# A change to a kernel

A Trainium2 kernel in Tile. Each change is traced through the code before it is run; then its result is given, and at the end why.

## The reference

~~~python
import numpy as np
import jax
import jax.numpy as jnp
def _softmax(x, axis=-1):
    return jax.nn.softmax(x, axis=axis)
def _gelu(x):
    return jax.nn.gelu(x, approximate=True)
def _silu(x):
    return jax.nn.silu(x)
def _sigmoid(x):
    return jax.nn.sigmoid(x)
def _layernorm(x, axis=-1, eps=1e-05):
    m = jnp.mean(x, axis=axis, keepdims=True)
    v = jnp.var(x, axis=axis, keepdims=True)
    return (x - m) / jnp.sqrt(v + eps)
def _scatter_add(tgt, idx, src, axis=0):
    return tgt.at[idx].add(src)
def _segment_sum(src, seg, n):
    return jax.ops.segment_sum(src, seg, n)
kernel_name = 'mk_prb_d1_jaxref_r4_628b53'
def setup_inputs(seed: int=0):
    np.random.seed(seed)
    _w = jnp.asarray
    def _L0_attn_setup():
        import jax, jax.numpy as jnp
        import numpy as np
        import math
        E = 512
        H = 16
        D = E // H
        def _alibi_slopes(n):
            def pow2_slopes(n):
                start = 2 ** (-2 ** (-(math.log2(n) - 3)))
                return [start * start ** i for i in range(n)]
            if math.log2(n).is_integer():
                return pow2_slopes(n)
            c = 2 ** math.floor(math.log2(n))
            return pow2_slopes(c) + _alibi_slopes(2 * c)[::2][:n - c]
        def _alibi_bias(seq_len):
            slopes = jnp.asarray(_alibi_slopes(H), dtype=jnp.float32)
            pos = jnp.arange(seq_len)
            rel = jnp.abs(pos[None, :] - pos[:, None]).astype(jnp.float32)
            return -slopes[:, None, None] * rel[None, :, :]
        key = jax.random.key(seed)
        ks = jax.random.split(key, 5)
        B, S = (2, 512)
        scale = 1.0 / math.sqrt(E)
        x = jax.random.normal(ks[0], (B, S, E), dtype=jnp.float32)
        Wq = jax.random.normal(ks[1], (E, E), dtype=jnp.float32) * scale
        Wk = jax.random.normal(ks[2], (E, E), dtype=jnp.float32) * scale
        Wv = jax.random.normal(ks[3], (E, E), dtype=jnp.float32) * scale
        Wo = jax.random.normal(ks[4], (E, E), dtype=jnp.float32) * scale
        z = jnp.zeros((E,), dtype=jnp.float32)
        return {'x': x, 'Wq': Wq, 'bq': z, 'Wk': Wk, 'bk': z, 'Wv': Wv, 'bv': z, 'Wo': Wo, 'bo': z}
    _L0_attn_in = _L0_attn_setup()
    def _L0_ffn_setup():
        import jax, jax.numpy as jnp
        import numpy as np
        TOP_K = 2
        key = jax.random.key(seed)
        k1, k2, k3, k4 = jax.random.split(key, 4)
        B, S, H, I, E = (2, 256, 512, 352, 8)
        hidden_states = jax.random.normal(k1, (B, S, H), dtype=jnp.float32)
        gate_w = jax.random.normal(k2, (E, H), dtype=jnp.float32) * (1.0 / np.sqrt(H))
        w1 = jax.random.normal(k3, (E, 2 * I, H), dtype=jnp.float32) * (1.0 / np.sqrt(H))
        w2 = jax.random.normal(k4, (E, H, I), dtype=jnp.float32) * (1.0 / np.sqrt(I))
        return {'hidden_states': hidden_states, 'gate_w': gate_w, 'w1': w1, 'w2': w2}
    _L0_ffn_in = _L0_ffn_setup()
    _d = {'L0_attn_x': _L0_attn_in['x'], 'L0_attn_Wq': _L0_attn_in['Wq'], 'L0_attn_bq': _L0_attn_in['bq'], 'L0_attn_Wk': _L0_attn_in['Wk'], 'L0_attn_bk': _L0_attn_in['bk'], 'L0_attn_Wv': _L0_attn_in['Wv'], 'L0_attn_bv': _L0_attn_in['bv'], 'L0_attn_Wo': _L0_attn_in['Wo'], 'L0_attn_bo': _L0_attn_in['bo'], 'L0_ffn_gate_w': _L0_ffn_in['gate_w'], 'L0_ffn_w1': _L0_ffn_in['w1'], 'L0_ffn_w2': _L0_ffn_in['w2']}
    _x0 = _d['L0_attn_x']
    _d['L0_attn_x'] = jax.random.normal(jax.random.fold_in(jax.random.key(seed), 1), (4, 1024, 512), dtype=_x0.dtype)
    del _x0
    return _d
def reference(L0_attn_x, L0_attn_Wq, L0_attn_bq, L0_attn_Wk, L0_attn_bk, L0_attn_Wv, L0_attn_bv, L0_attn_Wo, L0_attn_bo, L0_ffn_gate_w, L0_ffn_w1, L0_ffn_w2):
    def _L0_attn_ref(x, Wq, bq, Wk, bk, Wv, bv, Wo, bo):
        import jax, jax.numpy as jnp
        import numpy as np
        import math
        E = 512
        H = 16
        D = E // H
        def _alibi_slopes(n):
            def pow2_slopes(n):
                start = 2 ** (-2 ** (-(math.log2(n) - 3)))
                return [start * start ** i for i in range(n)]
            if math.log2(n).is_integer():
                return pow2_slopes(n)
            c = 2 ** math.floor(math.log2(n))
            return pow2_slopes(c) + _alibi_slopes(2 * c)[::2][:n - c]
        def _alibi_bias(seq_len):
            slopes = jnp.asarray(_alibi_slopes(H), dtype=jnp.float32)
            pos = jnp.arange(seq_len)
            rel = jnp.abs(pos[None, :] - pos[:, None]).astype(jnp.float32)
            return -slopes[:, None, None] * rel[None, :, :]
        B, S, _ = x.shape
        def proj(W, b):
            return (x @ W.T + b).reshape(B, S, H, D).transpose(0, 2, 1, 3)
        q = proj(Wq, bq)
        k = proj(Wk, bk)
        v = proj(Wv, bv)
        scores = jnp.einsum('bhqd,bhkd->bhqk', q, k) / math.sqrt(D)
        causal = jnp.triu(jnp.ones((S, S), dtype=bool), k=1)
        scores = jnp.where(causal[None, None], -jnp.inf, scores)
        scores = scores + _alibi_bias(S)[None]
        probs = jax.nn.softmax(scores, axis=-1)
        out = jnp.einsum('bhqk,bhkd->bhqd', probs, v)
        out = out.transpose(0, 2, 1, 3).reshape(B, S, E)
        return out @ Wo.T + bo
    def _L0_ffn_ref(hidden_states, gate_w, w1, w2):
        import jax, jax.numpy as jnp
        import numpy as np
        TOP_K = 2
        B, S, H = hidden_states.shape
        E = gate_w.shape[0]
        T = B * S
        x = hidden_states.reshape(T, H)
        logits = jnp.einsum('th,eh->te', x, gate_w)
        probs = jax.nn.softmax(logits, axis=-1)
        topw, sel = jax.lax.top_k(probs, TOP_K)
        topw = topw / jnp.sum(topw, axis=-1, keepdims=True)
        combine = jnp.zeros((T, E), dtype=x.dtype).at[jnp.arange(T)[:, None], sel].add(topw)
        gate_up = jnp.einsum('th,eoh->eto', x, w1)
        g, u = jnp.split(gate_up, 2, axis=-1)
        act = jax.nn.silu(g) * u
        expert_out = jnp.einsum('eti,ehi->eth', act, w2)
        out = jnp.einsum('eth,te->th', expert_out, combine)
        return out.reshape(B, S, H)
    x = L0_attn_x
    xn = _layernorm(x, axis=-1)
    x = x + _L0_attn_ref(xn, L0_attn_Wq, L0_attn_bq, L0_attn_Wk, L0_attn_bk, L0_attn_Wv, L0_attn_bv, L0_attn_Wo, L0_attn_bo) + _L0_ffn_ref(xn, L0_ffn_gate_w, L0_ffn_w1, L0_ffn_w2)
    return x
_drawn_inputs = setup_inputs
def setup_inputs(seed=0):
    import zlib
    import numpy as np
    out = dict(_drawn_inputs(seed))
    spreads = {'L0_attn_bq': (0.0, 0.389),
     'L0_attn_bk': (0.0, 0.8),
     'L0_attn_bv': (0.0, 0.1),
     'L0_attn_bo': (0.0, 0.1)}
    factors = {}
    for name, (base, spread) in spreads.items():
        noise = np.random.default_rng([zlib.crc32(name.encode()), seed]).standard_normal(out[name].shape)
        drawn = base * np.exp(spread * noise) if base else spread * noise
        out[name] = jnp.asarray(drawn.astype(out[name].dtype))
    for name, factor in factors.items():
        out[name] = (out[name] * factor).astype(out[name].dtype)
    return out
~~~

## The kernel

This version passes the check below. Parts that the changes do not touch are left out, as marked.

~~~python
import math
from contextlib import ExitStack
import concourse.bass as bass
import concourse.tile as tile
from concourse import mybir
from concourse.masks import make_identity
from concourse._compat import with_exitstack
F32 = mybir.dt.float32
BF16 = mybir.dt.bfloat16
U32 = mybir.dt.uint32
AF = mybir.ActivationFunctionType
ALU = mybir.AluOpType
PSUM = bass.MemoryType.PSUM
P = 128
EPS = 1e-5
MASKED = 1e30
HUGE = 3e38
def alibi_slopes(n):
    start = 2 ** (-(2 ** (-(math.log2(n) - 3))))
    return [start * start**i for i in range(n)]
@with_exitstack
def kernel_body(
# ... lines 23 to 38 left out
):
    nc = tc.nc
    T, E = x.shape
    S = T // B
    H = 16
    D = E // H
    HC = P // D
    NC = E // P
    NT = T // P
    ST = S // P
    QB = 512
    NQ = S // QB
    QT = QB // P
    NE = gateT.shape[1]
    FI = w2T.shape[1]
    slopes = alibi_slopes(H)
    const = ctx.enter_context(tc.tile_pool(name="const", bufs=1))
    dram = ctx.enter_context(tc.tile_pool(name="dram", bufs=1, space=bass.MemoryType.DRAM))
    LG = 4
    xn_d = [dram.tile([P, NC, LG * P], F32, name=f"xn_d{g}") for g in range(NT // LG)]
    xr_d = dram.tile([T, E], F32, name="xr_d")
    o_d = [dram.tile([P, NC, QB], F32, name=f"o_d{g}") for g in range(NT // QT)]
    ident = const.tile([P, P], F32, tag="ident", name="ident")
    identb = const.tile([P, P], BF16, tag="identb", name="identb")
    TOP = 2
    BLK = P
    HALF = BLK // 2
    PURE = T * TOP // BLK - (NE - 1)
    NBLK = PURE + (2 * (NE - 1) + NE) // 2
    ys_d = dram.tile([NBLK * BLK, E], F32, name="ys_d")
    slot = const.tile([P, TOP, NT], U32, tag="slot", name="slot")
    share = const.tile([P, NT, TOP], F32, tag="share", name="share")
    token = const.tile([P, NBLK], U32, tag="token", name="token")
    eid = const.tile([P, PURE + 2 * (NBLK - PURE)], U32, tag="eid", name="eid")
    ident = const.tile([P, P], F32, tag="ident", name="ident")
    identb = const.tile([P, P], BF16, tag="identb", name="identb")
    eps = const.tile([P, 1], F32, tag="eps", name="eps")
# ... lines 76 to 78 left out
    bq_sb = const.tile([P, NC], F32, tag="bq", name="bq_sb")
    bk_sb = const.tile([P, NC], F32, tag="bk", name="bk_sb")
    bv_sb = const.tile([P, NC], F32, tag="bv", name="bv_sb")
    bo_sb = const.tile([P, E], F32, tag="bo", name="bo_sb")
    def load_consts():
        nc.sync.dma_start(bq_sb, bq.rearrange("(c p) -> p c", p=P))
        nc.sync.dma_start(bk_sb, bk.rearrange("(c p) -> p c", p=P))
        nc.sync.dma_start(bv_sb, bv.rearrange("(c p) -> p c", p=P))
        nc.sync.dma_start(bo_sb, bo.partition_broadcast(P))
    qscale = const.tile([P, NC], F32, tag="qscale", name="qscale")
    def set_qscale():
        for h in range(H):
            p0 = (h % HC) * D
            nc.gpsimd.memset(
                qscale[p0 : p0 + D, h // HC : h // HC + 1], -1.0 / (math.sqrt(D) * slopes[h])
            )
    with ExitStack() as actx:
        wp = actx.enter_context(tc.tile_pool(name="wp", bufs=1))
        qkv = actx.enter_context(tc.tile_pool(name="qkv", bufs=1))
        sp = actx.enter_context(tc.tile_pool(name="sp", bufs=2))
        hctx = ExitStack()
        banks = {
            "ring": hctx.enter_context(tc.tile_pool(name="ps_h", bufs=7, space=PSUM)),
            "routing": hctx.enter_context(tc.tile_pool(name="ps_r", bufs=1, space=PSUM)),
        }
        def bank(shape, dtype, name):
            return banks["ring"].tile(shape, dtype, tag="s", name=name)
        INV = 3 + P // D
        NK = ST
        def set_attention():
            rel = wp.tile([P, S], F32, tag="rel", name="rel")
# ... lines 110 to 125 left out
            place = wp.tile([P, NK], F32, tag="place", name="place")
# ... lines 127 to 133 left out
            slope_sb = wp.tile([P, H], F32, tag="slope", name="slope_sb")
            kbias = wp.tile([P, H, NK], F32, tag="kbias", name="kbias")
# ... lines 136 to 138 left out
            qplace = wp.tile([P, QT, HC], F32, tag="qplace", name="qplace")
# ... lines 140 to 146 left out
            quarter = wp.tile([P, P], BF16, tag="quarter", name="quarter")
            nc.gpsimd.memset(quarter, 1.0)
            ones_b = wp.tile([P, P], BF16, tag="ones_b", name="ones_b")
# ... lines 150 to 163 left out
            pick_inv = wp.tile([P, P], BF16, tag="pick_inv", name="pick_inv")
# ... lines 165 to 169 left out
            for k in range(2):
                t3 = wp.tile([P, QT, HC, D], BF16, tag=f"terms{k}", name=f"terms{k}")
# ... lines 172 to 176 left out
        wv_sb = wp.tile([P, NC, E], F32, tag="wv", name="wv_sb")
        wo_sb = wp.tile([P, NC, E], F32, tag="wo", name="wo_sb")
        def load_wv():
            nc.sync.dma_start(wv_sb, wvT.rearrange("(i p) o -> p i o", p=P))
        def load_wo():
            nc.sync.dma_start(wo_sb, woT.rearrange("(i p) o -> p i o", p=P))
        every_row = wp.tile([P, NC, P], F32, tag="bv_rows", name="bv_rows")
        def project_bias():
            ps = bank([P, E], F32, name="pbv")
            for c in range(NC):
                nc.tensor.matmul(
                    ps,
                    lhsT=every_row[:, c, :],
                    rhs=wo_sb[:, c, :],
                    start=(c == 0),
                    stop=(c == NC - 1),
                )
            return ps
        units = [(b, c) for b in range(B) for c in range(NC)]
        xnT, qs, ks, vs, oTs, mTs = {}, {}, {}, {}, {}, {}
        lctx = ExitStack()
        ln = lctx.enter_context(tc.tile_pool(name="ln", bufs=2))
        def once(name, shape, dtype=F32):
            return ln.tile(shape, dtype, tag=name, name=name, bufs=1)
        def after_norm(name, shape, dtype=F32):
            return ln.tile(shape, dtype, tag="xg", name=name, bufs=XG)
        gate_sb = once("gate", [P, NC, D])
        nc.gpsimd.memset(gate_sb, 0.0)
        def load_gate():
            nc.sync.dma_start(gate_sb[:, :, :NE], gateT.rearrange("(c p) n -> p c n", p=P))
        top = const.tile([P, NT, 8], F32, tag="top8", name="top8")
# ... lines 208 to 213 left out
        NP = NT // 2
        XG, XZ = 5, 6
        def pair_rows(d, p):
            return d[2 * p * P : 2 * (p + 1) * P, :].rearrange("(n p) e -> p n e", p=P)
        def load_pair(p, split=()):
            if XG <= p < XG + XZ:
                t = sp.tile([P, S], F32, tag="z", name=f"xz{p}", bufs=XZ)
                t = t.rearrange("p (n e) -> p n e", n=2)
            else:
                t = ln.tile([P, 2, E], F32, tag="xg", name=f"xg{p}", bufs=XG)
# ... lines 224 to 230 left out
        def xt(t):
            return pairs[t // 2][:, t % 2, :]
        def norm_stats(g):
            mv = ln.tile([P, LG, 2], F32, tag="mv", name=f"mv{g}")
            for n in range(LG):
                stats = ln.tile([P, 6], F32, tag="stats", name=f"stats{g}_{n}")
                nc.vector.bn_stats(stats, xt(g * LG + n))
                nc.vector.bn_aggr(mv[:, n, :], stats)
            rstd = ln.tile([P, LG, 1], F32, tag="rstd", name=f"rstd{g}")
            mvs[g], rstds[g] = mv, rstd
        def norm_root(g):
            nc.scalar.activation(rstds[g], mvs[g][:, :, 1:2], AF.Sqrt, bias=eps)
        def norm_rows(g):
            mv, rstd = mvs.pop(g), rstds.pop(g)
            nc.vector.reciprocal(rstd, rstd)
            shift = ln.tile([P, 1], F32, tag="shift", name=f"shift{g}")
# ... lines 247 to 258 left out
        def norm_first():
            mv = ln.tile([P, LG, 2], F32, tag="mv", name="mv0")
            rstd = ln.tile([P, LG, 1], F32, tag="rstd", name="rstd0")
            def stats_(n):
                stats = ln.tile([P, 6], F32, tag="stats", name=f"stats0_{n}")
                nc.vector.bn_stats(stats, xt(n))
                nc.vector.bn_aggr(mv[:, n, :], stats)
                nc.scalar.activation(rstd[:, n, :], mv[:, n, 1:2], AF.Sqrt, bias=eps)
            def rows(n):
                r, m = rstd[:, n, :], mv[:, n, 0:1]
                nc.vector.reciprocal(r, r)
                if n % 2 == 0:
                    nc.vector.tensor_scalar(xt(n), xt(n), m, r, ALU.subtract, ALU.mult)
                    return
                shift = ln.tile([P, 1], F32, tag="shift", name=f"shift0_{n}")
                nc.vector.scalar_tensor_tensor(shift, m, -1.0, r, ALU.mult, ALU.mult)
                nc.scalar.activation(xt(n), xt(n), AF.Identity, bias=shift, scale=r)
# ... lines 276 to 280 left out
        def norm_turn(g):
            b, s = g // NQ, g % NQ
            if b == 0:
                xT = qkv.tile([P, NC, QB], F32, tag="xnT", name=f"xnT_{b}_{s}", bufs=2)
                xnT[b, s] = xT
            else:
                xT = ln.tile([P, NC, QB], F32, tag="xT", name=f"xT{g}", bufs=2)
# ... lines 288 to 299 left out
        def norm_gate(g):
# ... lines 301 to 313 left out
            lgT = ln.tile([P, LG * P], F32, tag="lgT", name=f"lgT{g}", bufs=1)
            nc.scalar.copy(lgT, plg)
            lgTs[g] = lgT
        def norm_top(g):
# ... lines 318 to 327 left out
            logits = ln.tile([P, LG, NE], F32, tag="logits", name=f"logits{g}")
# ... lines 329 to 333 left out
        NB = T // BLK
        def set_route():
            def ramp(name, n, step=1, channel=0):
                t = once(name, [P, n])
                nc.gpsimd.iota(
                    t,
                    pattern=[[step, n]],
                    base=0,
                    channel_multiplier=channel,
                    allow_small_or_imprecise_dtypes=True,
                )
                return t
# ... lines 346 to 369 left out
        psum = banks["routing"].tile([P, QB], F32, tag="o", name="routing")
        COLS = NBLK
# ... lines 372 to 377 left out
        def norm_pick(g):
            ts = slice(g * LG, (g + 1) * LG)
            idf = ln.tile([P, LG, TOP], F32, tag="idf", name=f"idf{g}")
# ... lines 381 to 393 left out
        def norm_rank(g):
            ts = slice(g * LG, (g + 1) * LG)
            for w, of in ((before, picked), (every, ahead_)):
                nc.tensor.matmul(
                    p_rank[:, ts, :].rearrange("p t e -> p (t e)"),
                    lhsT=w,
                    rhs=of[:, ts, :].rearrange("p t e -> p (t e)"),
                    start=(w is before),
                    stop=(w is every),
                    skip_group_check=True,
                )
        def count_pairs():
            nc.tensor.matmul(
                p_count, lhsT=every, rhs=ahead_[:, NT, :], start=True, stop=True, skip_group_check=True
            )
        def route():
            def prefix(src, n, name):
                d, k = 1, 0
                while d < n:
                    dst = once(f"{name}{k % 2}", list(src.shape))
                    nc.vector.tensor_copy(dst[..., :d], src[..., :d])
                    nc.vector.tensor_tensor(dst[..., d:], src[..., d:], src[..., : n - d], ALU.add)
                    src, d, k = dst, 2 * d, k + 1
                return src
            def small(name, n=NE):
                return once(name, [P, n])
# ... lines 420 to 455 left out
            def every_tile(v):
                return v.unsqueeze(1).to_broadcast([P, NT, NE])
# ... lines 458 to 476 left out
            NH = 2 * (NBLK - PURE)
# ... lines 478 to 495 left out
            CH = 8
            made = []
            def fill_table():
                t0, place_, both = made.pop(0)
                for k in range(TOP * CH):
                    nc.tensor.matmul(
                        ptab,
                        lhsT=place_[:, k // CH, k % CH, :],
                        rhs=both[:, k // CH, k % CH].rearrange("p v c -> p (v c)"),
                        start=(t0 == 0 and k == 0),
                        stop=(t0 + CH == NT and k == TOP * CH - 1),
                        skip_group_check=True,
                    )
            for t0 in range(0, NT, CH):
# ... lines 510 to 517 left out
                both = ln.tile([P, TOP, CH, 2, COLS], BF16, tag="xT", name=f"both{t0}", bufs=2)
# ... lines 519 to 548 left out
            ex = const.tile([P, NT, 1], F32, tag="ex", name="ex")
# ... lines 550 to 554 left out
        def load_x(b):
            for s in range(NQ):
                t = qkv.tile([P, NC, QB], F32, tag="xnT", name=f"xnT_{b}_{s}", bufs=2)
                nc.sync.dma_start(t, xn_d[b * NQ + s])
                xnT[b, s] = t
        wqks = {}
        def load_wqk(name, b, c):
            if (name, b, c) in wqks:
                return
            t = wp.tile([P, NC, P], F32, tag="wqk", name=f"w{name}_{b}_{c}", bufs=3)
            w = (wqT if name == "q" else wkT)[:, c * P : (c + 1) * P]
            nc.sync.dma_start(t, w.rearrange("(i p) o -> p i o", p=P))
            wqks[name, b, c] = t
        def qk_pieces(b, c):
# ... lines 569 to 573 left out
            def piece(which, s):
                ps = bank([P, QB], F32, name=f"p{which}_{b}_{c}_{s}")
                for i in range(NC):
                    nc.tensor.matmul(
                        ps,
                        lhsT=ws[which][:, i, :],
                        rhs=xnT[b, s][:, i, :],
                        start=(i == 0),
                        stop=(i == NC - 1),
                    )
                dst = qkv.tile([P, QB], F32, tag=which, name=f"{which}_{b}_{c}_{s}", bufs=5)
                if which == "q" and c < 2 and b == 0:
                    nc.scalar.activation(
                        dst,
                        ps,
                        AF.Identity,
                        bias=bqs[:, c : c + 1],
                        scale=qscale[:, c : c + 1],
                    )
                    qs[b, c, s] = dst
                elif which == "q":
                    nc.vector.tensor_scalar(
                        dst, ps, bq_sb[:, c : c + 1], qscale[:, c : c + 1], ALU.add, ALU.mult
                    )
                    qs[b, c, s] = dst
                else:
                    nc.scalar.activation(dst, ps, AF.Identity, bias=bk_sb[:, c : c + 1])
                    ks[b, c, s] = dst
            return [lambda w=w, s=s: piece(w, s) for s in range(NQ) for w in "qk"]
        def v_pieces(b):
            def piece(t):
                ps = bank([P, E], F32, name=f"pv_{b}_{t}")
                for i in range(NC):
                    nc.tensor.matmul(
                        ps,
                        lhsT=xnT[b, t // QT][:, i, (t % QT) * P : (t % QT + 1) * P],
                        rhs=wv_sb[:, i, :],
                        start=(i == 0),
                        stop=(i == NC - 1),
                    )
                v = qkv.tile([P, E], F32, tag="v", name=f"v_{b}_{t}", bufs=12)
                if b == 0:
                    nc.scalar.copy(v, ps)
                else:
                    nc.vector.tensor_copy(v, ps)
                vs[b, t] = v
            return [lambda t=t: piece(t) for t in range(ST)]
        FCH = [(f, min(P, FI - f)) for f in range(0, FI, P)]
        NF = len(FCH)
        w1r = w1T.rearrange("n (c p) f -> n p c f", p=P)
        NH_F = FI // P
        EH = E // 2
        def expert_pieces():
# ... lines 627 to 633 left out
            def mixed(k):
                return k >= PURE
            def w1_tile(name):
                return phase["ex"].tile([P, 2, FI], F32, tag="w1", name=f"w1_{name}", bufs=6)
            def w2_tile(name):
                return phase["ex"].tile([P, E], F32, tag="w2", name=f"w2_{name}", bufs=4)
# ... lines 640 to 658 left out
            def load_two(k, gu, c):
                for i, e in enumerate(es[k]):
                    w = w1_tile(f"{k}_{gu}_{c}_{i}")
                    nc.sync.dma_start(
                        w,
                        w1r[bass.ds(e, 1), :, c : c + 2, gu * FI : (gu + 1) * FI].rearrange(
                            "o p c f -> p (o c) f"
                        ),
                    )
                    for d in range(2):
                        w1s[k, gu, c + d, i] = w[:, d, :]
# ... lines 670 to 700 left out
            def load_rows(k):
                if k is None:
                    return
                r = phase["ex"].tile([P, E], F32, tag="xs", name=f"xs_{k}", bufs=3)
                nc.gpsimd.indirect_dma_start(
                    out=r[:, :],
                    out_offset=None,
                    in_=xr_d[:, :],
                    in_offset=bass.IndirectOffsetOnAxis(ap=token[:, k : k + 1], axis=0),
                )
                rows[k] = r
            def turn(k):
                if k is None:
                    return
                xsT[k] = phase["ex"].tile([P, NC, P], F32, tag="xsT", name=f"xsT_{k}", bufs=2)
                ps = bank([P, NC, P], F32, name=f"pxs_{k}")
                r = rows.pop(k)
                for c in range(NC):
                    nc.tensor.transpose(ps[:, c, :], r[:, c * P : (c + 1) * P], ident)
                nc.vector.tensor_copy(xsT[k], ps)
            def strips(ps, tokens, ws, **flags):
                for q in range(P // D):
                    cols = slice(q * D, (q + 1) * D)
                    nc.tensor.matmul(
                        ps[cols, :],
                        lhsT=tokens[:, cols],
                        rhs=ws[q * D // HALF],
                        skip_group_check=True,
                        **flags,
                    )
            def half_up(k, gu):
                ps = bank([P, FI], F32, name=f"p{('gate', 'up')[gu]}_{k}")
                for c in range(NC):
                    if mixed(k):
                        strips(
                            ps,
                            xsT[k][:, c, :],
                            [w1s.pop((k, gu, c, i)) for i in range(2)],
                            start=(c == 0),
                            stop=(c == NC - 1),
# ... lines 741 to 750 left out
            def gate(k):
                turn_act(lead.get(k))
                ps = half_up(k, 0)
                if mixed(k):
                    load_two(k, 1, 2)
                th = phase["ex"].tile([P, FI], F32, tag="th", name=f"th_{k}", bufs=2)
                nc.scalar.activation(th, ps, AF.Tanh, scale=0.5)
                nc.vector.scalar_tensor_tensor(th, th, 1.0, ps, ALU.add, ALU.mult)
                acts[k] = th
            def up(k):
                ps = half_up(k, 1)
                th = acts[k]
                acts[k] = phase["ex"].tile([P, FI], F32, tag="act", name=f"act_{k}", bufs=2)
                nc.vector.scalar_tensor_tensor(acts[k], th, 0.5, ps, ALU.mult, ALU.mult)
                load_w1(follow.get(k))
                turn(follow.get(k))
            def turn_act(k):
                if k is None:
                    return
                ps = bank([P, NF, P], F32, name=f"pact_{k}")
                a = acts.pop(k)
                for f, (f0, m) in enumerate(FCH):
                    nc.tensor.transpose(ps[:m, f, :], a[:, f0 : f0 + m], ident)
                actT[k] = phase["ex"].tile([P, NF, P], F32, tag="actT", name=f"actT_{k}", bufs=2)
# ... lines 775 to 779 left out
            def down(k, part=None):
                cols = slice(0, E) if part is None else slice(part * EH, (part + 1) * EH)
                n = cols.stop - cols.start
                y = bank([P, n], F32, name=f"ye_{k}_{part}")
                a = actT[k]
                for f, (_, m) in enumerate(FCH):
                    flags = dict(start=(f == 0), stop=(f == NF - 1))
                    if part is None:
                        nc.tensor.matmul(y, lhsT=a[:m, f, :], rhs=w2s.pop((k, f))[:m, :], **flags)
                    else:
                        ws = [w2s.pop((k, part, f, i))[:m, :] for i in range(2)]
                        strips(y, a[:m, f, :], ws, **flags)
                if not part:
                    ys[k] = phase["ex"].tile([P, E], F32, tag="ye", name=f"yr_{k}", bufs=2)
                r = ys[k]
                nc.vector.tensor_tensor(r[:, cols], y, bo_sb[:, cols], ALU.add)
                if part == 0:
                    load_w2(k, 1)
                    return
                nc.sync.dma_start(ys_d[k * BLK : (k + 1) * BLK, :], r)
                load_w2(follow.get(k))
            def begin():
                load_w1(blocks[0])
                load_w2(blocks[0])
                for k in blocks[:3]:
                    load_rows(k)
            pieces = [(0.0, begin), (0.6, lambda: turn(blocks[0]))]
            for k in blocks:
                pieces.append((2.9, lambda k=k: gate(k)))
                ups = [(2.9, lambda k=k: up(k))]
                rows_ = (0.0, lambda k=k: load_rows(ahead_of.get(k)))
                j = lead.get(k)
                if j is None:
                    downs = []
                elif mixed(j):
                    downs = [(1.5, lambda j=j, part=part: down(j, part)) for part in range(2)]
                else:
                    downs = [(2.8, lambda j=j: down(j))]
                if mixed(k) or j is not None and mixed(j):
                    pieces += downs[:1] + ups + downs[1:]
                else:
                    pieces += ups + downs
                pieces.append(rows_)
            k = blocks[-1]
            assert not mixed(k)
            pieces += [(0.5, lambda: turn_act(k)), (2.8, lambda: down(k))]
            return pieces
        def s_width(g):
            s, j = S_GROUPS[g]
            return QB - max(j * P - s * QB, 0)
        def final_pieces(b):
            held = {}
            def load(i):
                t = b * ST + i
                xr = phase["fin"].tile([P, E], F32, tag="xr" if b < B - 1 else "held", name=f"xr{t}", bufs=4 if b < B - 1 else ST)
                nc.sync.dma_start(xr, x[t * P : (t + 1) * P, :])
                o = None
                if b < B - 1:
                    o = phase["fin"].tile([P, NC, P], F32, tag="ot", name=f"ot{t}", bufs=4)
                    cols = slice((i % QT) * P, (i % QT + 1) * P)
                    nc.sync.dma_start(o, o_d[b * NQ + i // QT][:, :, cols])
                gs = []
                for j in range(TOP):
                    g = phase["fin"].tile([P, E], F32, tag="g", name=f"g{t}_{j}", bufs=8)
                    nc.gpsimd.indirect_dma_start(
                        out=g[:, :],
                        out_offset=None,
                        in_=ys_d[:, :],
                        in_offset=bass.IndirectOffsetOnAxis(ap=slot[:, j, t : t + 1], axis=0),
                    )
                    gs.append(g)
                held[i] = xr, o, gs
            def project(t, xr, lhsTs):
                y = bank([P, E], F32, name=f"y{t}")
                for c in range(NC):
                    nc.tensor.matmul(
                        y, lhsT=lhsTs[c], rhs=wo_sb[:, c, :], start=(c == 0), stop=(c == NC - 1)
                    )
                nc.vector.tensor_tensor(xr, y, xr, ALU.add)
                nc.sync.dma_start(out[t * P : (t + 1) * P, :], xr)
            def piece(i):
                t = b * ST + i
                xr, o, gs = held[i]
                for j in range(TOP):
                    nc.vector.scalar_tensor_tensor(
                        xr, gs[j], share[:, t, j : j + 1], xr, ALU.mult, ALU.add
                    )
                if o is not None:
                    project(t, xr, [o[:, c, :] for c in range(NC)])
            def rest(i):
                cols = slice((i % QT) * P, (i % QT + 1) * P)
                project(
                    b * ST + i, held[i][0], [oTs[b, c, i // QT][:, cols] for c in range(NC)]
                )
            return load, piece, rest
        M_GROUPS = []
        for tiles in [(QT - 1,)] + [(i, ST - 2 - i) for i in range(QT, ST - 1)] + [(ST - 1,)]:
            L = (tiles[0] + 1) * P
            chunks = [[(tiles[0], k0, min(QB, L - k0), 0)] for k0 in range(0, L, QB)]
            for i in tiles[1:]:
                chunks[-1].append((i, 0, (i + 1) * P, QB - (i + 1) * P))
            M_GROUPS += chunks
        assert all(sum(n for _, _, n, _ in parts) == QB for parts in M_GROUPS)
        S_GROUPS = [(s, j) for s in range(NQ) for j in range((s + 1) * QT)]
        by_width = sorted(range(len(S_GROUPS)), key=lambda g: (s_width(g), -g))
        m_steps = sorted(by_width[len(S_GROUPS) - len(M_GROUPS) :])
        leasts, left = {}, {}
        zs = {}
        def largest(b, c, g):
            if g not in m_steps:
                return
            parts = M_GROUPS[m_steps.index(g)]
            pss = [bank([P, QB], F32, name=f"m_{b}_{c}_{g}_{h}") for h in range(HC)]
            for i, k0, n, col in sorted(parts, key=lambda p: -p[2]):
                s = i // QT
                for h in range(HC):
# ... lines 896 to 903 left out
            if parts[0][1] == 0:
                for h in range(HC):
                    zs[h] = sp.tile([P, S], F32, tag="z", name=f"z_{b}_{c}_{g}_{h}", bufs=6)
            ends = []
            for i, k0, n, col in parts:
                s = i // QT
                if s not in leasts:
                    leasts[s] = (
                        sp.tile([P, NQ, QT, HC], F32, tag="least", name=f"l_{b}_{c}_{s}"),
                        sp.tile([P, QT, HC], F32, tag="total", name=f"total_{b}_{c}_{s}"),
# ... lines 914 to 916 left out
                L = (i + 1) * P
                z0 = k0 if s > 0 or L == QB else S - L
                for h in range(HC):
                    nc.vector.tensor_tensor_reduce(
# ... lines 921 to 923 left out
                        scale=1.0,
                        scalar=HUGE if k0 == 0 else lt[:, k0 // QB - 1, i % QT, h : h + 1],
                        op0=ALU.add,
                        op1=ALU.min,
                        accum_out=lt[:, k0 // QB, i % QT, h : h + 1],
                    )
                if k0 + n == L:
                    top = sp.tile([P, HC], F32, tag="top", name=f"top_{b}_{c}_{i}", bufs=4)
# ... lines 932 to 936 left out
                    )
                    ends.append((i, L, z0 + n - L, top, leasts[s][1]))
            z = dict(zs)
            def sums(h, i, L, z0, top, total):
                nc.scalar.activation(
                    z[h][:, z0 : z0 + L],
                    z[h][:, z0 : z0 + L],
                    AF.Exp,
                    bias=top[:, h : h + 1],
                    scale=-slopes[c * HC + h],
                    accum_out=total[:, i % QT, h : h + 1],
                )
            for h in range(HC):
                for e in ends:
                    late_sums.append(lambda h=h, e=e: sums(h, *e))
            for i, *_ in ends:
                s = i // QT
                left[s] -= 1
                if left[s] == 0:
                    later.append([3, lambda s=s: finish_largest(b, c, s)])
                    later.append([5, lambda s=s: turn_largest(b, c, s)])
        later, late_sums = [], []
        def run_sums(share=1):
            for _ in range(len(late_sums) // share):
                late_sums.pop(0)()
        def run_later():
            for e in list(later):
                e[0] -= 1
                if e[0] == 0:
                    later.remove(e)
                    e[1]()
        def finish_largest(b, c, s):
            lt, total = leasts.pop(s)
            f = sp.tile([P, QT, HC, 2], F32, tag="f", name=f"f_{b}_{c}_{s}")
            nc.vector.tensor_tensor(f[:, :, :, 0], qplace, lt[:, s], ALU.subtract)
            nc.vector.reciprocal(f[:, :, :, 1], total)
            for k in range(3):
                term = terms[s % 2][:, :, :, k : k + INV + 1 : INV]
                nc.vector.tensor_copy(term, f)
                if k < 2:
                    nc.vector.tensor_tensor(f, f, term, ALU.subtract)
        def turn_largest(b, c, s):
            t3 = terms[s % 2]
            pt = bank([P, QT, P], BF16, name=f"pt_{b}_{c}_{s}")
            for i in range(QT):
                nc.tensor.transpose(
                    pt[:, i, :], t3[:, i].rearrange("p h d -> p (h d)"), identb
                )
            mT = sp.tile([P, QT, P], BF16, tag="mT", name=f"mT_{b}_{c}_{s}", bufs=3)
            nc.vector.tensor_copy(mT, pt)
            mTs[b, c, s] = mT.rearrange("p i q -> p (i q)")
        probs = {}
        def scores(b, c, g):
# ... lines 990 to 1023 left out
            for h in range(HC):
                hh = c * HC + h
                pr = sp.tile([P, QB], F32, tag="pr", name=f"pr_{b}_{c}_{g}_{h}", bufs=8)
# ... lines 1027 to 1034 left out
                if diagonal:
# ... lines 1036 to 1043 left out
                    )
                prs.append(pr)
            probs[b, c, g] = prs
        invs = {}
        def spread_inverse(b, c, s):
            ps = bank([P, QB], F32, name=f"pi_{b}_{c}_{s}")
            nc.tensor.matmul(ps, lhsT=pick_inv, rhs=mTs[b, c, s], start=True, stop=True)
            inv = sp.tile([P, QB], F32, tag="inv", name=f"inv_{b}_{c}_{s}", bufs=1)
            nc.vector.tensor_copy(inv, ps)
            invs[b, c, s] = inv
        def last_group(g):
            s, j = S_GROUPS[g]
            return j == (s + 1) * QT - 1
        def values(b, c, gs):
            s, j0 = S_GROUPS[gs[0]]
            q0 = max(j0 * P - s * QB, 0)
            o = bank([P, QB], F32, name=f"o_{b}_{c}_{gs[0]}")
            for k, g in enumerate(gs):
                j = S_GROUPS[g][1]
                q1 = max(j * P - s * QB, 0)
                prs = probs.pop((b, c, g))
                for h in range(HC):
                    col = c * P + h * D
                    nc.tensor.matmul(
# ... lines 1068 to 1070 left out
                        start=(k == 0),
                        stop=(k == len(gs) - 1),
                        skip_group_check=True,
                    )
            if j0 == 0:
                oTs[b, c, s] = sp.tile(
                    [P, QB], F32, tag="oT", name=f"oT_{b}_{c}_{s}", bufs=NC * NQ
                )
                nc.vector.tensor_copy(oTs[b, c, s], o)
                return
            oT = oTs[b, c, s]
            nc.vector.tensor_tensor(oT[:, q0:], oT[:, q0:], o[:, q0:], ALU.add)
            def divide():
                nc.vector.tensor_tensor(oT, oT, invs.pop((b, c, s)), ALU.mult)
                if b < B - 1:
                    nc.sync.dma_start(o_d[b * NQ + s][:, c, :], oT)
            if last_group(gs[-1]):
                later.append([1, divide])
        NG = len(S_GROUPS)
        assert NG >= len(M_GROUPS)
        actx.enter_context(tc.manual_schedule(engines=None))
        def route_pieces():
            stages = route()
            return [lambda: next(stages, None) for _ in range(1 + NT // 8 + 1)]
        def final_all():
            ops = [final_pieces(b) for b in range(B)]
            order = [(ops[b], i) for b in range(B - 1) for i in range(ST)]
            for i in range(ST):
                order.insert(i * B + B - 1, (ops[B - 1], i))
            ahead = 3
            def prime():
                for ops_, i in order[:ahead]:
                    ops_[0](i)
            res = [prime]
            for k, (ops_, i) in enumerate(order):
                def one(k=k, ops_=ops_, i=i):
                    if k + ahead < len(order):
                        nxt, ni = order[k + ahead]
                        nxt[0](ni)
                    ops_[1](i)
                res.append(one)
            return res, ops[B - 1][2]
        phase = {}
        def begin_experts():
            lctx.close()
            phase["ctx"] = ExitStack()
            phase["ex"] = phase["ctx"].enter_context(tc.tile_pool(name="ex", bufs=2))
        def begin_final():
            phase["ctx"].close()
            phase["fin"] = actx.enter_context(tc.tile_pool(name="fin", bufs=2))
        finals, rest = final_all()
        COL = 1.0 / QB
        PROJ, JOIN = 3.6, 1.5
        fills = [(0.0, begin_experts)] + expert_pieces() + [(0.0, begin_final), (3.0, finals[0])]
        fills += [(JOIN if k % B == B - 1 else PROJ, f) for k, f in enumerate(finals[1:])]
        fills += [(PROJ, lambda i=i: rest(i)) for i in range(QT)]
        def unit_todo(n):
            b, c = units[n]
            late = QT if c == 0 and b > 0 else 0
            early = QT if c == NC - 1 and b + 1 < B else 0
            return late + early + (2 * NQ if n + 2 < len(units) else 0)
        AV = 2
        def fixed(n, g):
            w = 0.0
            if n >= 0:
                w = 1.3 * s_width(g)
                if g % AV == 0:
                    w += sum(s_width((g - k - 1) % NG) for k in range(AV))
            return COL * (w + (QB if g in m_steps and n + 1 < len(units) else 0))
        every_fixed = [fixed(n, g) for n in range(-1, len(units)) for g in range(NG)]
        rate = (
            sum(w for w, _ in fills)
            + PROJ * sum(unit_todo(n) for n in range(len(units)))
            + sum(every_fixed)
        ) / len(every_fixed)
        spent, gap = 0.0, 0
        def fill(g, todo, count, small):
# ... lines 1148 to 1151 left out
            def done(w):
                nonlocal spent, empty
                spent += w
                if empty and w > 0:
                    if g in m_steps:
                        small()
                    empty = False
            if g not in m_steps:
                small()
            while todo and (count - len(todo) + 0.5) * NG <= count * (g + 1):
                todo.pop(0)()
                done(PROJ)
            while fills and spent + (0.0 if empty else fills[0][0] / 2) <= target:
                w, f = fills.pop(0)
                f()
                done(w)
            if empty and g in m_steps:
                small()
        load_pair(0, (nc.sync, nc.scalar))
# ... lines 1171 to 1173 left out
        bqs = const.tile([P, NC], F32, tag="bqs", name="bqs")
        iota_row, iota_col, steps, before, every = set_route()
# ... lines 1176 to 1186 left out
        GR = NT // LG
        nc.vector.memset(ahead_[:, 0, :], 0.0)
        for i in range(GR + 4):
# ... lines 1190 to 1196 left out
            if i >= 3:
                proj.pop(0)()
            if 0 <= i - 2 < GR:
                norm_gate(i - 2)
# ... lines 1201 to 1209 left out
            if i == 2:
                proj.pop(0)()
            if 1 <= i <= GR:
                norm_turn(i - 1)
# ... lines 1214 to 1219 left out
        for i, piece in enumerate(route_pieces()):
# ... lines 1221 to 1228 left out
        banks["ring"] = actx.enter_context(tc.tile_pool(name="ps", bufs=8, space=PSUM))
        for _ in range(2):
            fills.pop(0)[1]()
        for piece in proj:
# ... lines 1233 to 1259 left out
                def small():
                    run_sums(2)
                    if last_group(g):
                        spread_inverse(b, c, S_GROUPS[g][0])
                    run_later()
# ... lines 1265 to 1272 left out
def kernel(**inputs):
# ... lines 1274 to 1279 left out
    B, S, E = x.shape
    def turned(name):
        a = _np.asarray(inputs[name])
        return _np.ascontiguousarray(_np.swapaxes(a, -1, -2))
# ... lines 1284 to 1299 left out
    for name, a in laid.items():
        arrays[f"in_{name}"] = a
        args.append(
            nc.dram_tensor(f"in_{name}", a.shape, _mybir.dt.from_np(a.dtype), kind="ExternalInput").ap()
        )
    args.append(nc.dram_tensor("out_0", (B * S, E), F32, kind="ExternalOutput").ap())
# ... lines 1306 to 1310 left out
~~~

## The check

Each version is built for the chip and then run in the instruction-level simulator with its race detector on. The run must end, and the outputs must be finite and agree with the reference within bounds. A version can fail by a data race, a semaphore race, a deadlock, NaN or inf, wrong values, a read of memory that it has not written, or a refusal by the build. The simulator fills memory that was never written with NaN and refuses most reads of bytes that still belong to an earlier tile. Tile gives a tile its slot at its first write; tiles of one tag take their slots in the order in which the code first writes them, while other ready work may be reordered; a deadlock over slots is found when the kernel is built.

## Change 1, to the kernel above

~~~diff
--- before.py
+++ after.py
@@ -829,16 +829,25 @@
             return QB - max(j * P - s * QB, 0)
         def final_pieces(b):
             held = {}
-            def load(i):
+            def load(i, xr=None, o=None):
                 t = b * ST + i
-                xr = phase["fin"].tile([P, E], F32, tag="xr" if b < B - 1 else "held", name=f"xr{t}", bufs=4 if b < B - 1 else ST)
+                if xr is None:
+                    xr = phase["fin"].tile(
+                        [P, E],
+                        F32,
+                        tag="xr" if b < B - 1 else "held",
+                        name=f"xr{t}",
+                        bufs=4 if b < B - 1 else ST,
+                    )
                 nc.sync.dma_start(xr, x[t * P : (t + 1) * P, :])
-                o = None
                 if b < B - 1:
-                    o = phase["fin"].tile([P, NC, P], F32, tag="ot", name=f"ot{t}", bufs=4)
+                    if o is None:
+                        o = phase["fin"].tile([P, NC, P], F32, tag="ot", name=f"ot{t}", bufs=4)
                     cols = slice((i % QT) * P, (i % QT + 1) * P)
                     nc.sync.dma_start(o, o_d[b * NQ + i // QT][:, :, cols])
-                gs = []
+                held[i] = xr, o
+            def gather(i):
+                t = b * ST + i
                 for j in range(TOP):
                     g = phase["fin"].tile([P, E], F32, tag="g", name=f"g{t}_{j}", bufs=8)
                     nc.gpsimd.indirect_dma_start(
@@ -847,8 +856,7 @@
                         in_=ys_d[:, :],
                         in_offset=bass.IndirectOffsetOnAxis(ap=slot[:, j, t : t + 1], axis=0),
                     )
-                    gs.append(g)
-                held[i] = xr, o, gs
+                    held[i] += (g,)
             def project(t, xr, lhsTs):
                 y = bank([P, E], F32, name=f"y{t}")
                 for c in range(NC):
@@ -856,22 +864,27 @@
                         y, lhsT=lhsTs[c], rhs=wo_sb[:, c, :], start=(c == 0), stop=(c == NC - 1)
                     )
                 nc.vector.tensor_tensor(xr, y, xr, ALU.add)
+            def store(t, xr):
                 nc.sync.dma_start(out[t * P : (t + 1) * P, :], xr)
             def piece(i):
+                xr, o = held[i][:2]
+                if o is not None:
+                    project(b * ST + i, xr, [o[:, c, :] for c in range(NC)])
+            def join(i):
                 t = b * ST + i
-                xr, o, gs = held[i]
+                xr, o, *gs = held[i]
                 for j in range(TOP):
                     nc.vector.scalar_tensor_tensor(
                         xr, gs[j], share[:, t, j : j + 1], xr, ALU.mult, ALU.add
                     )
                 if o is not None:
-                    project(t, xr, [o[:, c, :] for c in range(NC)])
+                    store(t, xr)
             def rest(i):
+                t = b * ST + i
                 cols = slice((i % QT) * P, (i % QT + 1) * P)
-                project(
-                    b * ST + i, held[i][0], [oTs[b, c, i // QT][:, cols] for c in range(NC)]
-                )
-            return load, piece, rest
+                project(t, held[i][0], [oTs[b, c, i // QT][:, cols] for c in range(NC)])
+                store(t, held[i][0])
+            return load, gather, piece, join, rest, held
         M_GROUPS = []
         for tiles in [(QT - 1,)] + [(i, ST - 2 - i) for i in range(QT, ST - 1)] + [(ST - 1,)]:
             L = (tiles[0] + 1) * P
@@ -1099,17 +1112,39 @@
                 order.insert(i * B + B - 1, (ops[B - 1], i))
             ahead = 3
             def prime():
-                for ops_, i in order[:ahead]:
-                    ops_[0](i)
-            res = [prime]
-            for k, (ops_, i) in enumerate(order):
-                def one(k=k, ops_=ops_, i=i):
-                    if k + ahead < len(order):
-                        nxt, ni = order[k + ahead]
+                o = qkv.tile([P, NC, QB], F32, tag="xnT", name="ot_first", bufs=2)
+                xr = wp.tile([P, NC, E], F32, tag="wv", name="xr_first")
+                for n, (op, i) in enumerate(order[:ahead]):
+                    op[0](i, xr[:, n, :], o[:, :, n * P : (n + 1) * P])
+            waiting, unjoined = list(range(len(order))), list(range(len(order)))
+            def gathered(upto):
+                while waiting and waiting[0] <= upto:
+                    op, i = order[waiting[0]]
+                    if i not in op[5]:
+                        return
+                    waiting.pop(0)
+                    op[1](i)
+            def begin():
+                gathered(1)
+            def late(k):
+                back = (len(order) - 1 - k) // 2
+                return min(back, 3)
+            res = [prime, lambda: order[0][0][2](order[0][1]), begin]
+            for k, (op, i) in enumerate(order):
+                def one(k=k, op=op, i=i):
+                    while unjoined and unjoined[0] <= k - late(k):
+                        m = unjoined.pop(0)
+                        order[m][0][3](order[m][1])
+                    if ahead <= k + ahead - 1 < len(order):
+                        nxt, ni = order[k + ahead - 1]
                         nxt[0](ni)
-                    ops_[1](i)
+                    gathered(min(k + 2, k + 3 - (k - unjoined[0]) if unjoined else len(order)))
+                    if k > 0:
+                        op[2](i)
+                    if k + 1 == len(order):
+                        assert not waiting and not unjoined
                 res.append(one)
-            return res, ops[B - 1][2]
+            return res, ops[B - 1][4]
         phase = {}
         def begin_experts():
             lctx.close()
@@ -1120,9 +1155,12 @@
             phase["fin"] = actx.enter_context(tc.tile_pool(name="fin", bufs=2))
         finals, rest = final_all()
         COL = 1.0 / QB
-        PROJ, JOIN = 3.6, 1.5
-        fills = [(0.0, begin_experts)] + expert_pieces() + [(0.0, begin_final), (3.0, finals[0])]
-        fills += [(JOIN if k % B == B - 1 else PROJ, f) for k, f in enumerate(finals[1:])]
+        PROJ, JOIN = 3.6, 0.6
+        fills = [(0.0, begin_experts)] + expert_pieces()
+        fills.insert(len(fills) - 4, (0.0, finals[0]))
+        fills.insert(len(fills) - 1, (PROJ, finals[1]))
+        fills += [(0.0, begin_final), (0.0, finals[2]), (0.0, finals[3])]
+        fills += [(JOIN if k % B == B - 2 else PROJ, f) for k, f in enumerate(finals[4:])]
         fills += [(PROJ, lambda i=i: rest(i)) for i in range(QT)]
         def unit_todo(n):
             b, c = units[n]
~~~

### Trace

1. The diff, hunk by hunk.
- `load` takes optional `xr` and `o`; the gathers move to a new `gather` (tag "g", `bufs=8`), which appends to `held[i]`.
- `project` loses its store; new `store` and `join`. `piece` only projects, `join` adds the experts and stores, `rest` projects and stores.
- `prime` loads three items into `ot_first` (tag "xnT", `bufs=2`) and `xr_first` (tag "wv", one slot). New `waiting`, `unjoined`, `gathered`, `late`; `one` is reordered.
- `fills`: `prime` and the first projection move inside the expert pieces; the weights change.

2. Numbers. B=4, ST=8, QT=4, NQ=2, NC=4, so `order` has 32 items and every k with k%4==3 belongs to batch 3 (tag "held", 8 slots). PURE=64-7=57, NBLK=57+11=68. `res` is prime, piece(0), begin, one(0..31); `finals[4:]` starts at one(1), so `k % B == B - 2` marks one(3), one(7) and so on, the batch-3 items. `late(k)` is 3 for k≤25, 2 for k=26,27, 1 for k=28,29 and 0 for k=30,31.

3. Shapes. `xr[:, n, :]` is [128,512] f32 and `o[:, :, n*P:(n+1)*P]` is [128,4,128], equal to the sources. Items 0..2 are batch 0, so `o` is loaded for each. `prime` touches no `phase["fin"]`, which is not yet open. Both tags keep their sizes, and the fin pool keeps its tags.

4. `one(k)` by hand. Order inside: joins up to k-late, load k+2 (for k≥1), gathers, piece(k). For k=2 to 30, after the joins `unjoined[0]` = k-late+1, so the second bound is k+3-(late-1) = k+4-late. With late=3 that is k+1.
- begin: gathers 0 and 1.
- k=0: no join, `unjoined[0]`=0, bound min(2,3)=2, gather 2.
- k=1: load 3, bound min(3,3)=3, gather 3, piece 1.
- k=2: load 4, bound min(4,3)=3, no gather, piece 2.
- k=3: join 0, load 5, bound min(5,4)=4, gather 4.
- k=10: join 7, load 12, gather 11, piece 10.
- k=25: join 22, load 27, gather 26.
- k=26: joins 23, 24; load 28; bound 28, gathers 27, 28.
- k=28: joins 26, 27; load 30; gather 30.
- k=29: join 28; load 31; gather 31.
- k=30: joins 29, 30; no load; piece 30.
- k=31: join 31; both lists are empty and the assert holds.

5. Is `held` keyed safely? `i not in op[5]` uses each batch's own dictionary, and each gather above follows its load. Every join finds two entries in `gs`.

6. Do the "g" slots suffice? At k=1 items 0..3 are live, 8 tiles. At k=3 join 0 frees two before gather 4. In steady state k-2..k+1 are live, 8 tiles; at k=26 items 25..28, also 8. Each gather is written after the join that frees its slot.

7. Do the "xr" slots (4) suffice now that the store comes later? At the load of k+2, the fin items not yet joined are k-2..k+2, five items. If none or two of them were batch 3 the count would differ: a window of five consecutive items holds at least one with k%4==3, and two when it starts on one. So at most 4 use "xr". Test k=6: join 3, load 8; live 4,5,6,8, four tiles. k=7: join 4 with its store, then load 9 takes that slot; the store is issued before the load, so the wait points backwards. k=10: live 8,9,10,12. The count reaches 4 and never 5.

8. "ot" slots (4): released after piece; at load k+2 the live ones are k..k+2, at most 3. "held" has 8 tiles for 8 items.

9. Does the order of join and piece hold at the end? At k=30 `late` is (31-30)//2=0, so the loop `unjoined[0] <= k - late(k)` joins item 30 before `op[2](i)` runs. Item 30 has 30%4=2, so it is not a batch-3 item; it is a batch-2 item (the last, t=23) with `o is not None`. `join` therefore runs `store(t, xr)` with x plus the expert terms only. `project` then adds `y` into `xr` afterwards, and `project` no longer stores. Tile orders the add after the store's read, so the DMA carries the unprojected rows. `rest` covers only batch 3. Rows 2944..3071 of `out` lack the whole attention term `o @ Wo`. The position check: the base list has 24 items and inserts land at 3,7,...,31, so index 30 is base item 23, (batch 2, i=7). For k=28 and 29, `late`=1 joins k-1, already projected; k=31 is batch 3, whose piece does nothing. One tile of 128 rows is finite and wrong on every schedule.

10. Can an earlier failure come from the borrowed slots? `xr_first` needs the single "wv" slot, free only after the last `v_pieces` matmul of batch 3; `unit_todo` puts the late four of those in unit (3,0). `ot_first` needs an "xnT" slot, and both hold batch 3's `xnT` until `qk_pieces(3,3)`, which by `n + 2 < len(units)` is issued in unit 13. If `prime` were issued before those readers, the DMA would wait for a slot; a cycle needs the readers to depend on something behind it, such as `load_wqk` on the sync queue or piece(0) on TensorE. `prime` sits four entries before the end of the expert pieces. The fills after it weigh about 24×3.6+8×0.6+4×3.6 plus some 9, near 115, while the expert pieces weigh about 68×8.6=585; so `prime` falls late, at roughly five sixths of the fills. Whether that is past unit 13's projections depends on `target` in `fill` and on the unit loop, which are left out. No finding is drawn from them.

11. Are `o_d` and `ys_d` written before their reads? `prime` reads `o_d[0]`, batch 0, stored by `divide` in units 0..3, far ahead of that point. The gathers begin in `finals[2]`, after the last `down(k)` has issued its `ys_d` store. Loads of later batches move at most one step earlier than before (k+2 against k+3 is in fact later), so `o_d` of batch 2 is no worse placed.

12. Piece(0) among the expert pieces takes one ring bank `y0` from 8, written and read within the piece; the VectorE add reads one PSUM input. It is inserted before the final `down`, whose `actT` is in SBUF, so no bank is held across it. `rest(i)` for i<4 follows one(31) in `fills`, after all batch-3 joins.

13. Weighing. The slot counts of "g", "xr", "ot" and "held" close by counting. A slot deadlock on "wv" or "xnT" would be met first, at build, but it rests on timing lines that are left out and the weights suggest a late placement. The store before the projection at k=30 is certain from printed lines. The forecast is a run that ends with finite outputs and 128 rows missing the attention projection, beyond the bounds.

Verdict before the run: it gives wrong values (chance of passing: 4 in 100).

### Result

The version gave wrong values.

~~~text
output 0 (4, 1024, 512): relative error 5.287e-02 (under 2e-2 is asked for); farthest at (2, 955, 45): -0.396207332611084 for -1.9235919713974
~~~

## Trying a fix

Step 9 found this fault: (2, 955, 45) lies in batch 2, rows 896 to 1023, tile i=7, which is item 30, and 5.287e-02 is the relative error over the whole output. `late` must stay at least 1 until the last step, whose `piece` does nothing.

~~~diff
--- before.py
+++ after.py
@@ -1129,5 +1129,5 @@
             def late(k):
                 back = (len(order) - 1 - k) // 2
-                return min(back, 3)
+                return max(min(back, 3), int(k + 1 < len(order)))
             res = [prime, lambda: order[0][0][2](order[0][1]), begin]
             for k, (op, i) in enumerate(order):
~~~

Only k=30 changes: `late` becomes 1, so it joins item 29 and projects item 30. Step k=31 then joins 30 and 31, storing item 30 with its projection. All loads and gathers are out by k=29, so holding item 30 one step longer costs no slot, and both lists still end empty. Earlier joins that store already follow their projections. The remaining risk is a second wrong tile hidden behind the reported maximum. Chance of passing: 94 in 100.

The patched version passed the check.

The passing run confirms that with `late` kept at 1 in trip 30 item 30's projection precedes its store; it was not run on a chip. The patch cures the fault, giving up only that tile's earlier join: items 30 and 31 are both joined in the last trip. "must stay at least 1" is too strong: it holds only while the joins stand before `op[2](i)`; joining item 30 after that call would also do.

## Why change 1 failed

For an item that `join` stores, `piece` must be written before `join`. The rule comes from the code: Tile keeps a store and a later add to one tile in the order written. Before the change one function held both: `piece` added the experts and then called `project`, which ended with the store. A chip would be harmed too (not run): the missing term follows from the program's dataflow.

The trace in hindsight. Step 9 decided it.

Step 7 counts "k-2..k+2, five items" at every load; that holds for 5≤k≤25 (below that the window is shorter or includes items 0..2, which `prime` loads outside the fin pool), but the window is four items at k=26, 27 and three at k=28, 29. The bound of 4 stands.

Step 10's "plus some 9, near 115" is too high: the four expert entries after `prime` weigh about 5 to 6, so the sum is near 111, and the estimate of five sixths stands. Steps 10 and 11 rested in part on left-out lines (`fill`, the unit loop). The failing version's run ended, so no slot deadlock arose on "wv", "xnT", "g" or "xr"; the patched version keeps `prime` unchanged.

To carry over. When a store is moved out of one stage into another and the lag between the stages changes over the loop, run the trips with the smallest lag by hand and check that the store is still written after the last add to that tile.
